# A change to a kernel

A Trainium2 kernel in raw Bass for eight cores. Each change is traced through the code before it is run; then its result is given, and at the end why.

## The inputs

From the reference program:

~~~python
kernel_name = 'mk_sandwich_d1_jaxref_1024_ee7b4f'
~~~

The reference program's inputs, by name, type and shape, before any split over the cores:

~~~text
L0_attn_x: float32 [8, 2048, 1024]
L0_attn_wq: float32 [1024, 1024]
L0_attn_wk: float32 [1024, 1024]
L0_attn_wv: float32 [1024, 1024]
L0_attn_wgq: float32 [1024, 512]
L0_attn_wgk: float32 [1024, 512]
L0_attn_wgv: float32 [1024, 512]
L0_attn_r_out_w: float32 [512, 1024]
L0_attn_gate_local_w: float32 [16, 64]
L0_attn_gate_remote_w: float32 [16, 64]
L0_attn_w_out: float32 [1024, 1024]
L0_ffn_packed_weight: int32 [262144]
L0_ffn_weight_scale: float32 [1]
L0_ffn_bias: float32 [1024]
~~~

## The kernel

This version passes the check below. Parts that the changes do not touch are left out, as marked.

~~~python
import contextlib
import numpy as np
import concourse.bass as bass
import concourse.mybir as mybir
from concourse.bass_utils import run_bass_kernel_spmd
from concourse.alu_op_type import AluOpType as OP
F32 = mybir.dt.float32
BF16 = mybir.dt.bfloat16
I32 = mybir.dt.int32
AF = mybir.ActivationFunctionType
AX = mybir.AxisListType.X
S = 2048
D = 1024
# ... lines 14 to 18 left out
NUNIT = 24
def projection(i):
    return i if i < 8 else i + 4
class Count:
    def __init__(self, sem):
        self.sem = sem
# ... lines 25 to 29 left out
def build_program():
# ... lines 31 to 41 left out
    wout_h = hbm_in("wout", [128, 8, 1024])
# ... lines 43 to 61 left out
    sb = lambda name, shape, dt=F32: es.enter_context(nc.sbuf_tensor(name, shape, dt))
    sem = lambda name: es.enter_context(nc.semaphore(name))
    def generation(*tensors):
        with contextlib.ExitStack() as g:
            return [g.enter_context(nc.sbuf_tensor(*t)) for t in tensors]
# ... lines 67 to 70 left out
    with es:
        ident = sb("identt", [128, 128])
        wg_s = sb("wgs", [128, 8, 32])
        pooled = sb("pooled", [128, 8, 64])
        gkbd = sb("gkbd", [128, 4, 128])
        gvbd = sb("gvbd", [128, 4, 128])
        stage = [sb(f"stage{i}", [128, 512]) for i in range(4)]
        gtmp = sb("gtmp", [128, 32])
        gr_tm = sb("grtm", [128, 16])
        sm = sb("small", [128, 128])
        col = lambda i, n=1: sm[:, i:i + n]
# ... lines 82 to 109 left out
        w_raw, w_sum = (wr0, wr1), (wt0, wt1)
# ... lines 111 to 130 left out
        x_ring, h_tm, vB12 = (xr0, xr1, xr2, xr3), (ht0, ht1), v_sum[3]
        lpT, lp, rst, grT = (lpT0, lpT1), (lp0, lp1), (rst0, rst1), (grT0, grT1)
        xs, mix, remg, z = (xs0, xs1), (mx0, mx1), (rm0, rm1), (z0, z1)
        (U1, U2, U3), (bias_bc, upper, lower, lmask) = region(
            "RU", 1536,
            [(f"U{i}", [128, 512], F32) for i in range(1, 4)],
            [("biasbc", [128, D], F32), ("uppers", [128, 128], I32), ("lowers", [128, 128], F32),
             ("lmasks", [128, 2, 64], F32)])
        ppS = es.enter_context(nc.psum_tensor("ppS", [128, 4, 512], F32))
        psum = [ppS[:, i] for i in range(4)]
        psum += [es.enter_context(nc.psum_tensor(f"pp{i}", [128, 512], F32))[:] for i in range(4, 8)]
# ... lines 142 to 148 left out
        ws_col, eps = col(126), col(127)
        low = col(88)
        unmagic = col(89)
        c_nb2 = 104
        d_id, d_small, d_gw = sem("d_id"), sem("d_small"), sem("d_gw")
        d_x = [sem(f"d_x{i}") for i in range(4)]
        d_wl = [sem(f"d_wl{i}") for i in range(2)]
        d_wr = [sem(f"d_wr{i}") for i in range(2)]
# ... lines 157 to 169 left out
        d_wo = sem("d_wo")
        p_hT, p_gp, p_gkv, p_m = sem("p_hT"), sem("p_gp"), sem("p_gkv"), sem("p_m")
        p_1, p_2, p_3, p_4, p_5, p_6, p_7 = [sem(f"p_{i}") for i in range(1, 8)]
# ... lines 173 to 175 left out
        a_ln, a_rs1, a_hT, a_gp = sem("a_ln"), sem("a_rs1"), sem("a_hT"), sem("a_gp")
        a_u1, a_u2, a_u3, a_c21 = sem("a_u1"), sem("a_u2"), sem("a_u3"), sem("a_c21")
        a_gkv, a_m, a_le, a_lpT, a_grT = (sem("a_gkv"), sem("a_m"), sem("a_le"), sem("a_lpT"),
                                          sem("a_grT"))
# ... lines 180 to 187 stand in the diff
        v_ls, v_lp, v_gr, v_rm = sem("v_ls"), sem("v_lp"), sem("v_gr"), sem("v_rm")
        v_nm, v_p2, v_r, v_mix = sem("v_nm"), sem("v_p2"), sem("v_r"), sem("v_mix")
# ... lines 190 to 200 left out
        def sync_program(E):
            def load_x(t):
                if t >= 4:
                    E.wait_ge(v_h, t - 3)
                E.dma_start(out=x_ring[t % 4][:], in_=x_h[128 * t:128 * (t + 1), :]
                            ).then_inc(d_x[t % 4], 16)
# ... lines 207 to 216 stand in the diff
                                "p c (k n) -> p c k n", n=128)
                            ).then_inc((d_wr if right else d_wl)[slot], 16)
            def load_vB(n, t):
                E.dma_start(out=t[:], in_=wv_h[n]).then_inc(d_vB[n], 16)
            load_x(0)
# ... lines 222 to 257 stand in the diff
            E.dma_start(out=wgv_s[:], in_=wgv_h).then_inc(d_wg, 16)
            E.wait_ge(p_gkv, 2)
            E.dma_start(out=wgqT_s[:], in_=wgqT_h).then_inc(d_wm, 16)
            E.dma_start(out=rout_s[:], in_=rout_h).then_inc(d_wm, 16)
            E.wait_ge(p_3, NUNIT)
            E.wait_ge(v_c11, NUNIT)
            E.wait_ge(v_c22, NUNIT)
            E.wait_ge(v_c12, NUNIT)
# ... lines 266 to 269 left out
            E.dma_start(out=bias_bc[:], in_=bass.AP(bias_h.tensor, 0, [[0, 128], [1, D]])
# ... lines 271 to 276 left out
            for i in range(4):
                E.wait_ge(d_st[i], 16 * (NUNIT + 2))
            for c in range(4):
# ... lines 280 to 288 stand in the diff
                E.dma_start(out=v_ring[T % 4][:], in_=v_d[T]).then_inc(d_v[T % 4], 16)
# ... lines 290 to 296 left out
            def store_rem(bk):
                for mp in range(4):
                    n = 4 * bk + mp
                    E.wait_ge(v_rm, n + 1)
                    E.dma_start(out=rem_d[2 * bk:2 * bk + 2, :, 256 * mp:256 * (mp + 1)
                                          ].rearrange("t p n -> p t n"),
                                in_=rst[n % 2][:]).then_inc(d_rs[n % 2], 16)
            def spread_gates(bk):
# ... lines 305 to 310 left out
                for hp in range(2):
                    E.dma_start(out=grb[bk % 2][64 * hp:64 * hp + 64],
                                in_=bass.AP(gr_d.tensor, 4096 * bk + 1024 * hp,
# ... lines 314 to 316 left out
            for bk in range(8):
                if 1 <= bk < 7:
                    store_rem(bk - 1)
# ... lines 320 to 325 stand in the diff
                        load_k(T)
# ... lines 327 to 374 left out
        def tensor_program(E):
            def transpose_h(t):
                E.wait_ge(v_h, t + 1)
                if t:
                    E.wait_ge(a_hT, 2 * t)
                for half in range(2):
                    for r in range(4):
                        c = 4 * half + r
                        i = E.matmul(psum[6 + half][:, 128 * r:128 * (r + 1)],
                                     h_tm[t % 2][:, 128 * c:128 * (c + 1)], ident[:],
                                     is_transpose=True, start=True, stop=True)
                    i.then_inc(p_hT, 1)
            def factors(u, p):
                P, r = divmod(u, 12)
                block = lambda tb, kh: hfm[:, 2 * P + tb, 4 * kh:4 * kh + 4]
# ... lines 390 to 397 left out
            def wait_weights(u, p):
# ... lines 399 to 408 left out
                if p in (1, 2):
                    E.wait_ge(d_wl[i % 2], 16 * (i // 2 + 1))
                elif p == 3:
                    E.wait_ge(d_wr[i % 2], 16 * (i // 2 + 1))
                else:
                    E.wait_ge(g_t, 4 * i + {5: 1, 6: 2, 7: 3, 4: 4}[p])
            def product(u, p, bank, start, done):
                wait_weights(u, p)
                a, b = factors(u, p)
                r = u % 12
                for k in range(4):
                    if r >= 8:
                        j = r - 8
                        i = E.matmul(bank, a[:, k, 128 * j:128 * (j + 1)], b[:, k],
                                     start=start and k == 0, stop=(k == 3),
                                     skip_group_check=True)
                    else:
                        i = E.matmul(bank, b[:, k], a[:, k], start=start and k == 0,
                                     stop=(k == 3), skip_group_check=True)
                i.then_inc(done, 1)
            def piece(u, p, bank, j, done):
# ... lines 430 to 433 left out
                                 stop=(j == 3 and k == 3), skip_group_check=True)
# ... lines 435 to 475 stand in the diff
                E.wait_ge(a_hT, 2 * j + 2)
                for n in range(2):
                    if j == 0:
                        E.wait_ge(d_wl[n], 16)
                    piece(n, 1, bank_x(n), j, p_1)
                    if n == 0 and j < 3:
                        transpose_h(j + 1)
                    piece(n, 2, bank_z(n), j, p_2)
            for t in range(4, 8):
                transpose_h(t)
            def latents():
                E.wait_ge(d_wg, 32)
                E.wait_ge(v_pool, 16)
                E.wait_ge(a_hT, 32)
                for bank, w in ((6, wgk_s), (7, wgv_s)):
                    for c in range(4):
                        for k in range(8):
                            i = E.matmul(psum[bank][:, 64 * c:64 * c + 64],
# ... lines 494 to 496 left out
            def fold():
                E.wait_ge(d_wm, 32)
                E.wait_ge(a_gkv, 4)
                for ib in range(8):
                    if ib >= 2:
                        E.wait_ge(a_m, ib - 1)
                    for c in range(4):
                        i = E.matmul(psum[4 + ib % 2][:, 128 * c:128 * (c + 1)],
                                     wgqT_s[:, c, 128 * ib:128 * (ib + 1)], gkbd[:, c],
                                     start=True, stop=True)
                    i.then_inc(p_m, 1)
            def folded_values(c):
# ... lines 509 to 523 stand in the diff
            E.wait_ge(v_c11, NUNIT)
            fold()
            def latent_scores(t):
# ... lines 527 to 530 left out
                for k in range(8):
                    h = hfm[:, t // 4, k, 128 * (t % 4):128 * (t % 4) + 128]
# ... lines 533 to 542 stand in the diff
                bk = t // 2
# ... lines 544 to 546 left out
                for c, rows in enumerate(chunks(bk)):
                    i = E.matmul(psum[5][0:rows, 128 * c:128 * (c + 1)],
# ... lines 549 to 554 left out
                E.matmul(psum[3][0:16, 0:128], gr_tm[:], ident[:],
                         is_transpose=True, start=True, stop=True).then_inc(p_grT, 1)
            def remote(bk, mp):
                n = 4 * bk + mp
                if mp == 0:
                    E.wait_ge(a_lpT, 2 * bk + 2)
                if n >= 2:
                    E.wait_ge(v_rm, n - 1)
                bank = psum[6 + n % 2]
                rows = chunks(bk)
                for ml in range(2):
                    out = bank[:].rearrange("p (t m n) -> p t m n", t=2, m=2)[:, :, ml]
                    for c, r in enumerate(rows):
                        m = 2 * mp + ml
                        i = E.matmul(out, Gp[0:r, c, 128 * m:128 * (m + 1)], lpT[bk % 2][0:r, c],
                                     start=(c == 0), stop=(c == len(rows) - 1))
                i.then_inc(p_r, 1)
            E.wait_ge(a_m, 8)
# ... lines 573 to 587 stand in the diff
                t, q = divmod(d, ND)
                if d:
                    E.wait_ge(a_exp, 4 * d)
                else:
                    E.wait_ge(a_gp, 8)
# ... lines 593 to 606 left out
            def transpose_p(d, pair):
# ... lines 608 to 613 left out
                for hi in range(2):
                    for s in range(0 if t else 1, 2):
                        i = E.matmul(psum[4][:, 256 * hi + 128 * s:256 * hi + 128 * (s + 1)],
# ... lines 617 to 619 left out
            def values(d):
# ... lines 621 to 628 left out
                elif d % 2 == 0:
                    E.wait_ge(v_mix, d // 2)
                for pair in range(2):
# ... lines 632 to 634 left out
                    for term in range(max(0, 1 - t), 3 if t >= 2 else 2):
                        for hi in range(2):
# ... lines 637 to 639 left out
                            i = E.matmul(psum[5][64 * hi:64 * hi + 64,
# ... lines 641 to 646 left out
            def out_proj(w, half, *ks):
                for k in ks:
                    if k == 0:
                        E.wait_ge(v_mix, 2 * w + 1)
# ... lines 651 to 657 stand in the diff
                    wo = (wo_b if k >= 4 else wo_a)[:, k % 4, 512 * half:512 * (half + 1)]
                    i = E.matmul(psum[6], mix[w % 2][:, k], wo, start=(k == 0), stop=(k == 7))
                    if k == 7:
                        i.then_inc(p_w, 1)
            def transpose_k(e, half):
# ... lines 663 to 668 left out
                for r in range(4):
                    c = 4 * half + r
                    i = E.matmul(psum[7][:, 128 * r:128 * (r + 1)], u[:, 128 * c:128 * (c + 1)],
                                 ident[:], is_transpose=True, start=True, stop=True)
                i.then_inc(p_kT, 1)
            def ffn(f, half):
# ... lines 675 to 679 left out
                for ic in range(8):
                    i = E.matmul(psum[7], kT[:, ic], tern[:, ic, 512 * half:512 * (half + 1)],
# ... lines 682 to 712 left out
        def vector_program(E):
            step = Count(v_step)
            def chained(instr):
                E.wait_ge(v_step, step.inc(instr))
# ... lines 717 to 721 left out
            E.memset(eps, 1.0e-5).then_inc(v_eps, 1)
# ... lines 723 to 725 left out
            E.memset(gvbd[:], 0.0).then_inc(v_zero, 1)
            def statistics(t):
                xr = x_ring[t % 4]
                E.wait_ge(d_x[t % 4], 16 * (t // 4 + 1))
                if t:
                    E.wait_ge(v_var1, t)
                bn(0, xr, 0)
                bn(0, xr, 1).then_inc(v_st1, 1)
            def variance(t):
# ... lines 735 to 737 left out
                aggregate(0).then_inc(v_var1, 1)
            def normalise(t):
                E.wait_ge(a_rs1, t + 1)
                chained(E.scalar_tensor_tensor(col(c_nb), col(c_mv), -1.0, col(c_rs), OP.mult,
                                               OP.mult))
                if t >= 2:
                    E.wait_ge(p_hT, 2 * (t - 1))
                E.tensor_scalar(h_tm[t % 2][:], x_ring[t % 4][:], col(c_rs), col(c_nb), OP.mult,
                                OP.add).then_inc(v_h, 1)
            def ln1(t):
                statistics(t)
                variance(t)
                normalise(t)
            def pool(t):
                E.wait_ge(a_hT, 2 * t + 2)
                j = t % 4
# ... lines 754 to 780 stand in the diff
                    E.wait_ge(a_hT, 2 * (8 * P + 4 + j) + 2)
                    if P:
                        E.wait_ge(p_7 if n == 3 else p_5, 12)
                    a21 = hfm[:, 2 * P + 1, 0:4, cols]
                    if n == 1:
                        E.tensor_tensor(h_sum[0][:, :, cols], a21, hfm[:, 2 * P + 1, 4:8, cols], OP.add
                                        ).then_inc(v_s1, 1)
                    else:
                        E.tensor_tensor(h_sum[2][:, :, cols], hfm[:, 2 * P, 0:4, cols], a21, OP.subtract
                                        ).then_inc(v_s3, 1)
            def scale(u):
                return 0.125 if u % 12 < 4 else 1.0
            def block_11(u):
                E.wait_ge(p_2, u + 1)
                E.wait_ge(a_u1, u + 1)
                if u:
                    E.wait_ge(d_st[0], 16 * u)
                E.scalar_tensor_tensor(stage[0][:], psum[3 if u == 1 else 4], scale(u), U1[:],
                                       OP.mult, OP.add).then_inc(v_c11, 1)
            def block_22(u):
                E.wait_ge(p_5, u + 1)
                E.wait_ge(a_u3, u + 1)
                if u:
                    E.wait_ge(d_st[2], 16 * u)
                E.scalar_tensor_tensor(stage[2][:], psum[2 + u % 2], scale(u), U3[:],
                                       OP.mult, OP.add).then_inc(v_c22, 1)
            def block_12(u):
                E.wait_ge(p_3, u + 1)
                E.wait_ge(a_u2, u + 1)
                if u:
                    E.wait_ge(d_st[3], 16 * u)
                E.scalar_tensor_tensor(stage[3][:], psum[2 + u % 2], scale(u), U2[:],
                                       OP.mult, OP.add).then_inc(v_c12, 1)
            statistics(0)
            for t in range(8):
                variance(t)
# ... lines 817 to 845 stand in the diff
            def unpack(n):
# ... lines 847 to 852 left out
            E.wait_ge(p_3, NUNIT)
            E.tensor_copy(MW[:, :, 0:32], wg_s[:]).then_inc(v_wgc, 1)
            E.wait_ge(d_small, 80)
            chained(E.tensor_scalar(ws_col, ws_col, 1.0 / 127.0, None, OP.mult))
            def latent_shift(t):
                bk, b = t // 2, t % 2
                o, w = off(bk), width(bk)
# ... lines 860 to 866 stand in the diff
                chained(E.reduce_max(col(c_mx, 8), every.rearrange("p (n h) -> p h n", h=8), axis=AX))
                if t >= 2:
                    E.wait_ge(p_lpT, t - 1)
                E.tensor_tensor(lp[b][:, 0:w].rearrange("p (n h) -> p n h", h=8),
                                every.rearrange("p (n h) -> p n h", h=8),
                                bass.AP(sm, c_mx, [[128, 128], [0, w // 8], [1, 8]]),
                                OP.subtract).then_inc(v_ls, 1)
            def latent_norm(t):
# ... lines 875 to 877 left out
                chained(E.tensor_scalar(gtmp[:], gtmp[:], 1.0, None, OP.add))
                E.reciprocal(gl_s[:, t], gtmp[:, 16:32])
                if t:
                    E.wait_ge(p_grT, t)
                E.reciprocal(gr_tm[:], gtmp[:, 0:16]).then_inc(v_gr, 1)
                probs = lp[b][:, 0:w]
                chained(E.reduce_sum(col(c_sum, 8), probs.rearrange("p (n h) -> p h n", h=8), axis=AX))
                chained(E.reciprocal(col(c_sum, 8), col(c_sum, 8)))
                view = probs.rearrange("p (n h) -> p n h", h=8)
                E.tensor_tensor(view, view, bass.AP(sm, c_sum, [[128, 128], [0, w // 8], [1, 8]]),
                                OP.mult).then_inc(v_lp, 1)
            def gate_remote(bk, mp):
                n = 4 * bk + mp
                E.wait_ge(p_r, n + 1)
                if mp == 0:
                    E.wait_ge(d_grb[bk % 2], 32 * (bk // 2 + 1))
                if n >= 2:
                    E.wait_ge(d_rs[n % 2], 16 * (n // 2))
                E.tensor_tensor(rst[n % 2][:],
                                psum[6 + n % 2].rearrange("p (t n) -> p t n", t=2),
                                grb[bk % 2][:, :, 256 * mp:256 * (mp + 1)], OP.mult
                                ).then_inc(v_rm, 1)
            for t in range(NT):
                latent_shift(t)
                latent_norm(t)
                if t < 4:
# ... lines 904 to 910 stand in the diff
                t = d // ND
                heads = ppS[:, 2 * pair:2 * pair + 2]
                every = bass.AP(upper, 0, [[128, 128], [0, 2], [1, 128]])
                oldest = heads[:, :, 0:128] if t >= 2 else bass.AP(sm, 88, [[128, 128], [0, 2],
                                                                            [0, 128]])
                E.wait_ge(p_sc, 4 * d + 2 * pair + 2)
                chained(E.copy_predicated(heads[:, :, 256:384], every, oldest))
                E.reduce_max(col(c_nm + 4 * (d % 2) + 2 * pair, 2),
                             heads[:, :, 128 if t else 256:384], axis=AX, negate=True
                             ).then_inc(v_nm, 1)
            def factor(d):
# ... lines 922 to 926 left out
                chained(E.reciprocal(col(c, 4), col(c_l + 4 * (d % 2), 4)))
                E.tensor_tensor(col(c, 4), col(c, 4), gl_s[:, t, 4 * q:4 * q + 4], OP.mult
                                ).then_inc(v_r, 1)
            def newest(d, pair):
                E.wait_ge(a_pt, 2 * d + pair + 1)
                E.wait_ge(p_pv, d)
                E.tensor_tensor(P2[pair][:], PT[pair][:, :, 1],
                                bass.AP(lower, 0, [[128, 128], [0, 2], [1, 128]]), OP.mult
# ... lines 935 to 945 left out
            def residual(e):
# ... lines 947 to 952 left out
                E.scalar_tensor_tensor(y1[e % 3][:], ao[e % 2][:], col(c_rs + 1), xs[e % 2][:],
                                       OP.mult, OP.add).then_inc(v_y1, 1)
# ... lines 955 to 959 left out
            def quantize(e):
# ... lines 961 to 966 left out
                E.tensor_scalar(u[:], u[:], col(c_s), MAGIC, OP.mult, OP.add).then_inc(v_k, 1)
                E.tensor_scalar(col(c_fsc + e % 2), col(c_d), ws_col, None, OP.mult)
            def ffn_out(f, half):
# ... lines 970 to 973 left out
                E.scalar_tensor_tensor(z[f % 2][:, hs], psum[7], col(c_fsc + f % 2),
                                       bias_bc[:, hs], OP.mult, OP.add).then_inc(v_z, 1)
            for d in range(ND * (NT + 4)):
# ... lines 977 to 1015 left out
                if q == 3 and second:
                    E.wait_ge(v_z, 2 * f + 2)
                    bn(3, z[f % 2], 0)
                    chained(bn(3, z[f % 2], 1))
# ... lines 1020 to 1025 left out
                if t == 0:
                    gate_remote(6 + q // 2, 2 * (q % 2))
                    gate_remote(6 + q // 2, 2 * (q % 2) + 1)
        def scalar_program(E):
            lns = Count(a_ln)
            def rsqrt(c, done):
                E.wait_ge(a_ln, lns.inc(E.activation(col(c_rs + c), col(c_mv + 2 * c + 1), AF.Ln,
                                                     bias=eps)))
                E.activation(col(c_rs + c), col(c_rs + c), AF.Exp, scale=-0.5).then_inc(done, 1)
            def rs1(t):
                E.wait_ge(v_var1, t + 1)
                if t:
                    E.wait_ge(v_h, t)
                rsqrt(0, a_rs1)
            def hT_out(t):
                for half in range(2):
                    E.wait_ge(p_hT, 2 * t + half + 1)
                    E.copy(hfm[:, t // 4, 4 * half:4 * half + 4, 128 * (t % 4):128 * (t % 4) + 128],
                           psum[6 + half][:].rearrange("p (k n) -> p k n", n=128)
                           ).then_inc(a_hT, 1)
            def scale(u):
                return 0.125 if u % 12 < 4 else 1.0
            def partial(u, out, done, taken, freed):
# ... lines 1049 to 1060 stand in the diff
                E.wait_ge(done, u + 1)
                if r >= 8:
                    out = v_d[8 * P + 4 * rows + r - 8, :, 512 * half:512 * (half + 1)]
                    src = stage[n][:]
                else:
                    tb = 2 * P + rows
                    out = (k_d if r >= 4 else q_d)[4 * tb:4 * tb + 4, :, 4 * half + r % 4
# ... lines 1068 to 1106 stand in the diff
                    E.wait_ge(p_gkv, j + 1)
                    for hp in range(2):
                        rows = slice(64 * hp, 64 * hp + 64)
# ... lines 1110 to 1115 stand in the diff
                    E.copy(MW[:, ib, 32:544].rearrange("p (n h) -> p h n", h=8),
                           psum[4 + ib % 2][:].rearrange("p (h n) -> p h n", n=64)
                           ).then_inc(a_m, 1)
            def folded_values_out(c):
                for half in range(2):
# ... lines 1121 to 1132 stand in the diff
            store(NUNIT - 1, 3, v_c12)
            fold_out()
            def latent_exp(t):
                w = width(t // 2)
                E.wait_ge(v_ls, t + 1)
                E.activation(gtmp[:], gtmp[:], AF.Exp, scale=-1.0).then_inc(a_le, 1)
                E.activation(lp[t % 2][:, 0:w], lp[t % 2][:, 0:w], AF.Exp, scale=0.125
                             ).then_inc(a_le, 1)
            def latents_T_out(t):
# ... lines 1142 to 1148 left out
                if full:
                    i = E.copy(dst[:, 0:full, 128 * b:128 * b + 128],
                               psum[5][:, 0:128 * full].rearrange("p (c n) -> p c n", n=128))
                if full < len(rows):
                    i = E.copy(dst[0:64, full, 128 * b:128 * b + 128],
                               psum[5][0:64, 128 * full:128 * full + 128])
                i.then_inc(a_lpT, 1)
                E.wait_ge(p_grT, t + 1)
                if bk >= 2:
                    E.wait_ge(d_gr[bk % 2], 16 * (bk // 2))
# ... lines 1159 to 1166 stand in the diff
            def exps(d, pair):
                n = 256 if d >= ND else 128
                for hi in range(2):
# ... lines 1170 to 1173 left out
                    E.activation(Pb[d % 2][:, j, 256 - n:256], ppS[:, j, 384 - n:384],
                                 AF.Exp, bias=col(c_nm + 4 * (d % 2) + j),
                                 accum_out=col(c_l + 4 * (d % 2) + j)).then_inc(a_exp, 1)
            def p_out(d, pair):
# ... lines 1178 to 1180 left out
                src = psum[4].rearrange("p (h s n) -> p h s n", s=2, n=128)
                if d >= ND:
                    E.copy(PT[pair][:], src).then_inc(a_pt, 1)
                else:
                    E.copy(PT[pair][:, :, 1], src[:, :, 1]).then_inc(a_pt, 1)
            def attn_out(w, half):
# ... lines 1187 to 1189 left out
                E.copy(ao[w % 2][:, 512 * half:512 * (half + 1)], psum[6]).then_inc(a_ao, 1)
            def kT_out(e, half):
# ... lines 1192 to 1194 left out
                E.activation(kT[:, 4 * half:4 * half + 4],
                             psum[7].rearrange("p (c n) -> p c n", n=128), AF.Identity,
                             bias=unmagic).then_inc(a_kT, 1)
            for d in range(ND * (NT + 4)):
# ... lines 1199 to 1221 left out
                if q == 1 and third:
# ... lines 1223 to 1225 left out
                    E.activation(yo[g % 2][:], z[g % 2][:], AF.Identity, scale=col(c_rs + 3),
                                 bias=col(c_nb + 3)).then_inc(a_n4, 1)
# ... lines 1228 to 1234 left out
        def gpsimd_program(E):
            def weight_sums(i):
                slot = i % 2
                b11, b21, b12, b22 = [w_raw[slot][:, c] for c in range(4)]
                t1, t2, t3, t4 = [w_sum[slot][:, c] for c in range(4)]
                E.wait_ge(d_wl[slot], 16 * (i // 2 + 1))
                E.wait_ge(d_wr[slot], 16 * (i // 2 + 1))
                if i >= 2:
                    E.wait_ge(p_3, projection(i - 2) + 1)
# ... lines 1244 to 1248 left out
                E.tensor_tensor(t4, b21, t2, OP.subtract).then_inc(g_t, 1)
            def value_weight_sums():
# ... lines 1251 to 1256 stand in the diff
                E.wait_ge(g_tv, 1)
                E.tensor_tensor(t2, vB22[:], t1, OP.subtract).then_inc(g_tv, 1)
                E.tensor_tensor(t3, vB22[:], vB12[:], OP.subtract).then_inc(g_tv, 1)
                E.wait_ge(g_tv, 3)
                E.tensor_tensor(t4, vB21[:], t2, OP.subtract).then_inc(g_tv, 1)
            def sums(P):
                for j in range(4):
                    cols = slice(128 * j, 128 * (j + 1))
                    E.wait_ge(v_s1, 4 * P + j + 1)
                    if P:
                        E.wait_ge(p_6, 12)
                    E.tensor_tensor(h_sum[1][:, :, cols], h_sum[0][:, :, cols], hfm[:, 2 * P, 0:4, cols],
                                    OP.subtract).then_inc(g_s2, 1)
                for j in range(4):
                    cols = slice(128 * j, 128 * (j + 1))
                    E.wait_ge(g_s2, 4 * P + j + 1)
                    if P:
                        E.wait_ge(p_3, 12)
                    E.tensor_tensor(h_sum[3][:, :, cols], hfm[:, 2 * P, 4:8, cols], h_sum[1][:, :, cols],
                                    OP.subtract).then_inc(g_s4, 1)
            def unpack(n):
# ... lines 1278 to 1280 left out
                if n == 0:
                    E.wait_ge(p_3, NUNIT)
# ... lines 1283 to 1291 stand in the diff
            weight_sums(8)
            weight_sums(9)
            sums(1)
# ... lines 1295 to 1298 left out
            for d in range(ND * (NT + 4)):
                t, q = divmod(d, ND)
                n = 256 if t else 128
                if d < NSLOT:
                    E.wait_ge(v_r, d + 1)
                    for j in range(4):
                        i = E.tensor_scalar(Pb[d % 2][:, j, 256 - n:256], Pb[d % 2][:, j, 256 - n:256],
                                            col(c_r + 4 * (d % 2) + j), None, OP.mult)
# ... lines 1307 to 1382 left out
~~~

## The check

Each version is built for the chip and then run in the instruction-level simulator with its race detector on. The run must end, and the outputs must be finite and agree with the reference within bounds. A version can fail by a data race, a semaphore race, a deadlock, NaN or inf, wrong values, a read of memory that it has not written, or a refusal by the build. The simulator fills memory that was never written with NaN and refuses most reads of bytes that still belong to an earlier tile.

## Change 1, to the kernel above

~~~diff
--- before.py
+++ after.py
@@ -180,8 +180,8 @@
         a_exp, a_pt, a_ao, a_rs2 = sem("a_exp"), sem("a_pt"), sem("a_ao"), sem("a_rs2")
         a_rs3, a_kT, a_rs4, a_n4 = sem("a_rs3"), sem("a_kT"), sem("a_rs4"), sem("a_n4")
         v_st1 = sem("v_st1")
-        v_step, v_var1, v_h, v_pool, v_wg = (sem("v_step"), sem("v_var1"), sem("v_h"),
-                                             sem("v_pool"), sem("v_wg"))
+        v_step, v_var1, v_h, v_pool = sem("v_step"), sem("v_var1"), sem("v_h"), sem("v_pool")
+        v_gl, v_gr2 = sem("v_gl"), sem("v_gr2")
         v_eps, v_zero, v_wgc = sem("v_eps"), sem("v_zero"), sem("v_wgc")
         v_c11, v_c22, v_c12, v_s1, v_s3 = (sem("v_c11"), sem("v_c22"), sem("v_c12"), sem("v_s1"),
                                            sem("v_s3"))
@@ -207,10 +207,10 @@
             def load_w(i, right):
                 m, slot = i % 4, i % 2
                 if i >= 2:
-                    E.wait_ge(p_3, projection(i - 2) + 1)
+                    E.wait_ge(p_3 if right else p_2, projection(i - 2) + 1)
                     E.wait_ge(g_t, 4 * (i - 2) + 4)
                     if i < 6:
-                        E.wait_ge(v_wg, i - 1)
+                        E.wait_ge(v_gr2 if right else v_gl, i - 1)
                 E.dma_start(out=w_raw[slot][:, 2 * right:2 * right + 2],
                             in_=(wk_h if i // 4 % 2 else wq_h)[m][:, 2 * right:2 * right + 2
                                                                    ].rearrange(
@@ -222,36 +222,42 @@
             E.dma_start(out=ident[:], in_=ident_h).then_inc(d_id, 16)
             load_w(0, 0)
             load_x(1)
+            load_x(2)
             load_w(1, 0)
-            load_x(2)
             load_x(3)
+            load_x(4)
+            load_x(5)
             load_w(0, 1)
-            for t in range(4, 8):
-                load_x(t)
-            load_w(1, 1)
+            load_x(6)
+            load_x(7)
             E.dma_start(out=gwl_s[:], in_=bass.AP(gwl_h.tensor, 0, [[0, 128], [1, D]])
                         ).then_inc(d_gw, 16)
             E.dma_start(out=gwr_s[:], in_=bass.AP(gwr_h.tensor, 0, [[0, 128], [1, D]])
                         ).then_inc(d_gw, 16)
+            load_w(1, 1)
             E.dma_start(out=ws_col, in_=bass.AP(ws_h.tensor, 0, [[0, 128], [1, 1]])
                         ).then_inc(d_small, 16)
             for t in range(8, 12):
                 load_x(t)
+            load_w(2, 0)
             load_vB(1, vB21)
             load_vB(3, vB22)
-            for i in range(2, 8):
+            load_w(3, 0)
+            load_w(2, 1)
+            load_w(4, 0)
+            load_x(12)
+            load_w(3, 1)
+            load_x(13)
+            load_w(5, 0)
+            load_x(14)
+            load_w(4, 1)
+            load_x(15)
+            load_vB(0, vB11)
+            load_vB(2, vB12)
+            for i in range(6, 16):
                 load_w(i, 0)
-                load_w(i, 1)
-                if i < 4:
-                    load_x(8 + 2 * i)
-                    load_x(9 + 2 * i)
-                if i == 5:
-                    E.wait_ge(v_wg, 4)
-                    load_vB(0, vB11)
-                    load_vB(2, vB12)
-            for i in range(8, 16):
-                load_w(i, 0)
-                load_w(i, 1)
+                load_w(i - 1, 1)
+            load_w(15, 1)
             E.wait_ge(p_3, projection(15) + 1)
             E.wait_ge(g_t, 64)
             E.dma_start(out=wgk_s[:], in_=wgk_h).then_inc(d_wg, 16)
@@ -280,9 +286,11 @@
                 E.dma_start(out=Gp[:, c], in_=bass.AP(g_d.tensor, 16 * 1024 * c,
                                                       [[1024, 16], [65536, 8], [1, 1024]])
                             ).then_inc(d_gp, 16)
-            E.wait_ge(p_m, 8)
-            E.dma_start(out=wo_a[:], in_=wout_h[:, 0:4]).then_inc(d_wo, 16)
-            E.dma_start(out=wo_b[:], in_=wout_h[:, 4:8]).then_inc(d_wo, 16)
+            def load_wout(k):
+                if k == 0:
+                    E.wait_ge(p_m, 8)
+                E.dma_start(out=(wo_b if k >= 4 else wo_a)[:, k % 4], in_=wout_h[:, k]
+                            ).then_inc(d_wo, 16)
             def load_k(T):
                 E.dma_start(out=k_ring[T % 4][:], in_=k_d[T]).then_inc(d_k[T % 4], 16)
             def load_v(T):
@@ -320,6 +328,9 @@
                 spread_gates(bk)
                 if bk in (1, 3, 5):
                     load_pk((bk + 1) // 2)
+                if 2 <= bk < 6:
+                    load_wout(2 * bk - 4)
+                    load_wout(2 * bk - 3)
                 if bk == 1:
                     E.wait_ge(p_lsc, 4)
                     for T in range(3):
@@ -435,41 +446,54 @@
                 if j == 3:
                     i.then_inc(done, 1)
             def bank_x(u):
-                return psum[u % 2]
+                return psum[(0, 1, 5)[u % 3]]
             def bank_y(u):
                 return psum[2 + u % 2]
             def bank_z(u):
                 return psum[3 if u == 1 else 4]
+            def product_1(u):
+                if u >= 3:
+                    E.wait_ge(a_c21, u - 2)
+                product(u, 1, bank_x(u), True, p_1)
+            def product_2(u):
+                E.wait_ge(v_c11, u)
+                product(u, 2, bank_z(u), True, p_2)
+            def product_3(u):
+                E.wait_ge(v_c22, u + 1)
+                product(u, 3, bank_y(u), False, p_3)
             def product_4(u):
                 E.wait_ge(a_u3, u + 1)
                 product(u, 4, bank_x(u), False, p_4)
-            def product_3(u):
-                E.wait_ge(v_c22, u + 1)
-                product(u, 3, bank_y(u), False, p_3)
-            def unit(u):
-                if u >= 2:
-                    E.wait_ge(a_c21, u - 1)
-                    product(u, 1, bank_x(u), True, p_1)
-                if u:
-                    product_4(u - 1)
+            def product_5(u):
                 if u >= 2:
                     E.wait_ge(v_c12, u - 1)
                 elif u == 1:
                     E.wait_ge(v_c11, 2)
                 product(u, 5, bank_y(u), True, p_5)
-                if u:
-                    product_3(u - 1)
+            def product_6(u):
                 E.wait_ge(a_u1, u + 1)
                 product(u, 6, bank_x(u), False, p_6)
+            def product_7(u):
+                E.wait_ge(a_u2, u + 1)
+                product(u, 7, bank_x(u), False, p_7)
+            def step(u):
+                if u != 1:
+                    product_5(u)
+                if u:
+                    product_4(u - 1)
+                    product_3(u - 1)
+                if 3 <= u < 7:
+                    transpose_h(2 * u + 3)
+                product_6(u)
+                if u == 0:
+                    product_5(1)
+                elif u < NUNIT - 1:
+                    product_2(u + 1)
+                product_7(u)
+                if u < NUNIT - 2:
+                    product_1(u + 2)
                 if 2 <= u < 6:
                     transpose_h(2 * u + 4)
-                if u >= 2:
-                    E.wait_ge(v_c11, u)
-                    product(u, 2, bank_z(u), True, p_2)
-                E.wait_ge(a_u2, u + 1)
-                product(u, 7, bank_x(u), False, p_7)
-                if 2 <= u < 6:
-                    transpose_h(2 * u + 5)
             E.wait_ge(d_id, 16)
             transpose_h(0)
             for j in range(4):
@@ -509,15 +533,14 @@
                 for half in range(2):
                     n = 2 * c + half
                     if n == 0:
-                        E.wait_ge(a_c21, NUNIT)
-                        E.wait_ge(v_c12, NUNIT)
-                    if n >= 3:
-                        E.wait_ge(a_gp, n - 2)
-                    E.matmul(psum[n % 3], gvbd[:, c], rout_s[:, c, 512 * half:512 * (half + 1)],
+                        E.wait_ge(a_gkv, 4)
+                    if n >= 2:
+                        E.wait_ge(a_gp, n - 1)
+                    E.matmul(psum[6 + n % 2], gvbd[:, c], rout_s[:, c, 512 * half:512 * (half + 1)],
                              start=True, stop=True).then_inc(p_gp, 1)
             for n in range(NUNIT):
-                unit(n)
-                if n == 22:
+                step(n)
+                if n == 21:
                     latents()
             product_4(NUNIT - 1)
             product_3(NUNIT - 1)
@@ -533,10 +556,10 @@
                     i = E.matmul(psum[4][:, 0:n], h, MW[:, k, 32 - off(bk):32 - off(bk) + n],
                                  start=(k == 0), stop=(k == 7))
                 if bk == 7:
-                    E.wait_ge(a_gp, 8)
+                    E.wait_ge(v_c12, NUNIT)
                     for k in range(8):
                         h = hfm[:, t // 4, k, 128 * (t % 4):128 * (t % 4) + 128]
-                        i = E.matmul(psum[t - 14][:, 0:32], h, MW[:, k, 0:32],
+                        i = E.matmul(psum[t - 12][:, 0:32], h, MW[:, k, 0:32],
                                      start=(k == 0), stop=(k == 7))
                 i.then_inc(p_lsc, 1)
             def transpose_latents(t):
@@ -573,15 +596,21 @@
             E.wait_ge(v_wgc, 1)
             for t in range(NT):
                 latent_scores(t)
-                if t < 4:
-                    folded_values(t)
-                if t == 4:
+                if t < 2:
+                    folded_values(2 * t)
+                    folded_values(2 * t + 1)
+                if t == 5:
                     E.wait_ge(d_gp, 64)
-                if t >= 4:
+                    remote(0, 0)
+                    remote(0, 1)
+                if t >= 6:
                     remote((t - 4) // 2, 2 * (t % 2))
                 if t:
                     transpose_latents(t - 1)
-                if t >= 4:
+                if t == 5:
+                    remote(0, 2)
+                    remote(0, 3)
+                if t >= 6:
                     remote((t - 4) // 2, 2 * (t % 2) + 1)
             transpose_latents(NT - 1)
             def scores(d):
@@ -651,7 +680,7 @@
                         if w or half:
                             E.wait_ge(a_ao, 2 * w + half)
                         else:
-                            E.wait_ge(d_wo, 32)
+                            E.wait_ge(d_wo, 128)
                             E.wait_ge(v_rm, 32)
                     if k == 4:
                         E.wait_ge(v_mix, 2 * w + 2)
@@ -754,27 +783,26 @@
                 E.reduce_sum(pooled[:, :, 4 * t:4 * t + 4],
                              hfm[:, t // 4, :, 128 * j:128 * (j + 1)].rearrange(
                                  "p k (s q) -> p k s q", q=32), axis=AX).then_inc(v_pool, 1)
-            def gate_weights(m):
-                E.wait_ge(d_wl[m % 2], 16 * (m // 2 + 1))
-                E.wait_ge(d_wr[m % 2], 16 * (m // 2 + 1))
-                E.wait_ge(*((v_wg, m) if m else (d_gw, 32)))
-                for right in range(2):
-                    block = w_raw[m % 2][:, 2 * right:2 * right + 2].rearrange(
-                        "p a k n -> p (a k) n")
-                    p = 4 * right + m
-                    for side, gw in ((0, gwr_s), (1, gwl_s)):
-                        gview = bass.AP(gw, 128 * p, [[D, 128], [0, 8], [1, 128]])
-                        chained(E.tensor_tensor(prod[:], block, gview, OP.mult))
-                        heads = prod[:].rearrange("p k (h d) -> p k h d", d=64)
-                        if side == 0:
-                            i = E.reduce_sum(bass.AP(wg_s, p, [[256, 128], [32, 8], [8, 2]]), heads,
-                                             axis=AX)
-                        else:
-                            i = E.reduce_sum(wg_s[:, :, 16 + 2 * p:18 + 2 * p], heads, axis=AX)
-                        if side and right:
-                            i.then_inc(v_wg, 1)
-                        else:
-                            chained(i)
+            def gate_weights(m, right):
+                E.wait_ge((d_wr if right else d_wl)[m % 2], 16 * (m // 2 + 1))
+                if m == 0 and right == 0:
+                    E.wait_ge(d_gw, 32)
+                elif right:
+                    E.wait_ge(v_gl, m + 1)
+                else:
+                    E.wait_ge(v_gr2, m)
+                block = w_raw[m % 2][:, 2 * right:2 * right + 2].rearrange("p a k n -> p (a k) n")
+                p = 4 * right + m
+                for side, gw in ((0, gwr_s), (1, gwl_s)):
+                    gview = bass.AP(gw, 128 * p, [[D, 128], [0, 8], [1, 128]])
+                    chained(E.tensor_tensor(prod[:], block, gview, OP.mult))
+                    heads = prod[:].rearrange("p k (h d) -> p k h d", d=64)
+                    if side == 0:
+                        chained(E.reduce_sum(bass.AP(wg_s, p, [[256, 128], [32, 8], [8, 2]]), heads,
+                                             axis=AX))
+                    else:
+                        E.reduce_sum(wg_s[:, :, 16 + 2 * p:18 + 2 * p], heads, axis=AX
+                                     ).then_inc(v_gr2 if right else v_gl, 1)
             def sums(P, n):
                 for j in range(4):
                     cols = slice(128 * j, 128 * (j + 1))
@@ -817,29 +845,43 @@
                 if t < 7:
                     statistics(t + 1)
                 normalise(t)
-                if t in (4, 5):
-                    block_11(t - 4)
             sums(0, 1)
+            block_11(0)
             sums(0, 3)
+            block_11(1)
             for n in range(NUNIT):
                 if n < 2:
-                    for t in range(4 * n, 4 * n + 4):
-                        pool(t)
+                    pool(4 * n)
+                    pool(4 * n + 1)
                 if 2 <= n < 6:
-                    for t in (2 * n + 4, 2 * n + 5):
-                        ln1(t)
+                    ln1(2 * n + 4)
                 if n < 4:
-                    gate_weights(n)
-                if 3 <= n < 7:
-                    pool(2 * n + 2)
-                    pool(2 * n + 3)
+                    gate_weights(n, 0)
+                elif n == 4:
+                    pool(8)
+                    pool(9)
+                elif n == 5:
+                    pool(11)
                 if n:
                     block_12(n - 1)
                 if n == 11:
                     sums(1, 1)
-                if n >= 2:
-                    block_11(n)
+                if n < 4:
+                    gate_weights(n, 1)
+                elif n < 6:
+                    ln1(2 * n + 5)
+                    pool(2 * n + 2)
+                if 0 < n < NUNIT - 1:
+                    block_11(n + 1)
                 block_22(n)
+                if n < 2:
+                    pool(4 * n + 2)
+                    pool(4 * n + 3)
+                elif n < 4:
+                    ln1(2 * n + 5)
+                elif n == 6:
+                    for t in range(13, 16):
+                        pool(t)
                 if n == 11:
                     sums(1, 3)
             block_12(NUNIT - 1)
@@ -860,7 +902,7 @@
                 E.wait_ge(p_lsc, t + 1)
                 if t:
                     E.wait_ge(a_le, 2 * t)
-                E.tensor_copy(gtmp[:], psum[4 if bk < 7 else t - 14][:, 0:32])
+                E.tensor_copy(gtmp[:], psum[4 if bk < 7 else t - 12][:, 0:32])
                 seen = psum[4][:, o + w - 64:o + w]
                 chained(E.tensor_tensor(seen, seen, lmask[:, b], OP.add))
                 every = psum[4][:, o:o + w]
@@ -904,7 +946,10 @@
                     unpack(t)
                 elif t >= 6:
                     unpack(t - 2)
-                if t >= 4:
+                if t == 5:
+                    for mp in range(4):
+                        gate_remote(0, mp)
+                if t >= 6:
                     gate_remote((t - 4) // 2, 2 * (t % 2))
                     gate_remote((t - 4) // 2, 2 * (t % 2) + 1)
             def shift(d, pair):
@@ -1049,12 +1094,14 @@
                 E.wait_ge(done, u + 1)
                 if u:
                     E.wait_ge(freed, u)
-                E.activation(out[:], psum[u % 2], AF.Copy, scale=scale(u)).then_inc(taken, 1)
+                E.activation(out[:], psum[(0, 1, 5)[u % 3]], AF.Copy, scale=scale(u)
+                             ).then_inc(taken, 1)
             def block_21(u):
                 E.wait_ge(p_4, u + 1)
                 if u:
                     E.wait_ge(d_st[1], 16 * u)
-                E.activation(stage[1][:], psum[u % 2], AF.Copy, scale=scale(u)).then_inc(a_c21, 1)
+                E.activation(stage[1][:], psum[(0, 1, 5)[u % 3]], AF.Copy, scale=scale(u)
+                             ).then_inc(a_c21, 1)
             def store(u, n, done):
                 P, r = divmod(u, 12)
                 rows, half = int(n in (1, 2)), int(n in (2, 3))
@@ -1068,39 +1115,6 @@
                                                    ].rearrange("t p n -> p t n")
                     src = stage[n][:].rearrange("p (t n) -> p t n", n=128)
                 E.dma_start(out=out, in_=src).then_inc(d_st[n], 16)
-            E.wait_ge(v_eps, 1)
-            E.activation(col(90), eps, AF.Ln)
-            rs1(0)
-            for t in range(8):
-                if t < 4:
-                    rs1(t + 1)
-                hT_out(t)
-                if t in (3, 4):
-                    partial(t - 3, U1, p_1, a_u1, v_c11)
-                if t in (4, 5):
-                    store(t - 4, 0, v_c11)
-                if 3 <= t < 6:
-                    rs1(t + 2)
-            for n in range(NUNIT):
-                if 2 <= n < 6:
-                    rs1(2 * n + 4)
-                if n >= 2:
-                    partial(n, U1, p_1, a_u1, v_c11)
-                if 2 <= n < 6:
-                    rs1(2 * n + 5)
-                if n:
-                    block_21(n - 1)
-                    store(n - 1, 1, a_c21)
-                    store(n - 1, 2, v_c22)
-                    store(n - 1, 3, v_c12)
-                partial(n, U2, p_6, a_u2, v_c12)
-                if 2 <= n < 6:
-                    hT_out(2 * n + 4)
-                if n >= 2:
-                    store(n, 0, v_c11)
-                partial(n, U3, p_7, a_u3, v_c22)
-                if 2 <= n < 6:
-                    hT_out(2 * n + 5)
             def latents_out():
                 E.wait_ge(v_zero, 1)
                 for j, dst in ((0, gkbd), (1, gvbd)):
@@ -1110,6 +1124,43 @@
                         E.activation(dst[rows, :, 64 * hp:64 * hp + 64],
                                      psum[6 + j][rows, 0:256].rearrange("p (c n) -> p c n", n=64),
                                      AF.Copy, scale=1.0 / 32.0).then_inc(a_gkv, 1)
+            E.wait_ge(v_eps, 1)
+            E.activation(col(90), eps, AF.Ln)
+            rs1(0)
+            for t in range(8):
+                if t < 7:
+                    rs1(t + 1)
+                hT_out(t)
+                if t == 3:
+                    partial(0, U1, p_1, a_u1, v_c11)
+            store(0, 0, v_c11)
+            partial(1, U1, p_1, a_u1, v_c11)
+            store(1, 0, v_c11)
+            for n in range(NUNIT):
+                if 2 <= n < 6:
+                    rs1(2 * n + 4)
+                if n:
+                    block_21(n - 1)
+                    store(n - 1, 1, a_c21)
+                    store(n - 1, 2, v_c22)
+                if 3 <= n < 7:
+                    hT_out(2 * n + 3)
+                if n:
+                    store(n - 1, 3, v_c12)
+                partial(n, U2, p_6, a_u2, v_c12)
+                if 4 <= n < 6:
+                    rs1(2 * n + 5)
+                if 0 < n < NUNIT - 1:
+                    store(n + 1, 0, v_c11)
+                partial(n, U3, p_7, a_u3, v_c22)
+                if n < NUNIT - 2:
+                    partial(n + 2, U1, p_1, a_u1, v_c11)
+                if 2 <= n < 4:
+                    rs1(2 * n + 5)
+                if 2 <= n < 6:
+                    hT_out(2 * n + 4)
+                if n == 21:
+                    latents_out()
             def fold_out():
                 for ib in range(8):
                     E.wait_ge(p_m, ib + 1)
@@ -1121,12 +1172,11 @@
                     n = 2 * c + half
                     E.wait_ge(p_gp, n + 1)
                     E.wait_ge(d_st[n % 4], 16 * (NUNIT + n // 4))
-                    E.copy(stage[n % 4][:], psum[n % 3]).then_inc(a_gp, 1)
+                    E.copy(stage[n % 4][:], psum[6 + n % 2]).then_inc(a_gp, 1)
                     E.wait_ge(a_gp, n + 1)
                     E.dma_start(out=g_d[2 * c:2 * c + 2, :, 512 * half:512 * (half + 1)
                                         ].rearrange("h n o -> (h n) o"), in_=stage[n % 4][:]
                                 ).then_inc(d_st[n % 4], 16)
-            latents_out()
             block_21(NUNIT - 1)
             store(NUNIT - 1, 1, a_c21)
             store(NUNIT - 1, 2, v_c22)
@@ -1159,8 +1209,9 @@
                 E.copy(grT[bk % 2][:, b], psum[3][0:16, 0:128]).then_inc(a_grT, 1)
             for t in range(NT):
                 latent_exp(t)
-                if t < 4:
-                    folded_values_out(t)
+                if t < 2:
+                    folded_values_out(2 * t)
+                    folded_values_out(2 * t + 1)
                 if t:
                     latents_T_out(t - 1)
             latents_T_out(NT - 1)
@@ -1251,6 +1302,7 @@
                 t1, t2, t3, t4 = [t[:] for t in v_sum]
                 E.wait_ge(v_h, NT)
                 E.wait_ge(p_hT, 2 * NT)
+                E.wait_ge(v_gr2, 4)
                 for n in range(4):
                     E.wait_ge(d_vB[n], 16)
                 E.tensor_tensor(t1, vB12[:], vB11[:], OP.subtract).then_inc(g_tv, 1)
@@ -1283,9 +1335,10 @@
                 E.tensor_copy(out, pk_t[:]).then_inc(g_pk, 1)
                 E.wait_ge(g_pk, n + 1)
                 E.tensor_scalar(out, out, 1.0, None, OP.subtract).then_inc(g_tern, 1)
+            E.wait_ge(v_h, 7)
             weight_sums(0)
+            sums(0)
             weight_sums(1)
-            sums(0)
             for i in range(2, 8):
                 weight_sums(i)
             value_weight_sums()
~~~

### Trace

1. The diff, in order.
- Semaphores: `v_wg` goes; `v_gl` and `v_gr2` come.
- `load_w`: left halves wait on `p_2`/`v_gl`, right halves on `p_3`/`v_gr2`.
- Sync: new order of `x_ring`, `w_raw` and `vB` loads; `v_wg` 4 before vB11/vB12 goes.
- `load_wout`: eight DMAs on `d_wo`, placed in the `bk` loop; the consumer waits for 128.
- `bank_x`: psum 0, 1, 5 by `u % 3` instead of 0, 1. `unit` becomes `step`.
- `folded_values`: banks 6/7 instead of 0 to 2; `latents()` after step 21.
- `latent_scores` at `bk == 7`: gate columns to `psum[t - 12]`, banks 2/3; wait is `v_c12`.
- `remote(0, *)` moves to t = 5; two folded values per t.
- Vector: `gate_weights(m, right)`, reordered LN, pool and blocks, same moves for `gate_remote`.
- Scalar: reads follow `(0, 1, 5)`; `latents_out` runs at n == 21; stores and rs1 reordered.
- GpSimd: `v_h` 7 first, `sums(0)` before `weight_sums(1)`, `v_gr2` 4 in the value sums.

2. Left weight reuse. `load_w(2, 0)` waits `p_2` 1, `g_t` 4, `v_gl` 1. Readers of a left half are products 1 and 2, the weight sums and the left gate pass. Product 1(u) is issued at step u-2 and product 2(u) at step u-1, and the Trainium skill (TensorE page) states that matmuls complete in program order, so `p_2` covers product 1. Right halves: product 3, `g_t`, `v_gr2`. Closed.

3. Does the queue order deadlock in the prefix? x4 needs `v_h` 1 and x5 needs `v_h` 2; neither needs `load_w(0, 1)`. Of the weight loads PE needs only `d_wl[0]`, `d_wl[1]` there. Scalar at t = 3 waits `p_1` 1, which follows `hT_out(3)`. `store(0, 0)` waits `v_c11` 1, given by `block_11(0)` after `sums(0, 1)`, which needs `a_hT` 16, already issued by Scalar. `partial(1, U1)` then frees `block_11(1)`. Closed.

4. Main loop, early trips. Step 0: 5(0), 6(0), 5(1), 7(0), 1(2). 1(2) needs `load_w(2, 0)`, whose `v_gl` 1 comes from `gate_weights(0, 0)` ahead of `block_22(0)`. Step 1: 1(3) needs `load_w(3, 0)` with `v_gl` 2 from vector n = 1 and `g_t` 8 from `weight_sums(1)`; present. Step 2: 1(4) needs `g_t` 12, which needs `load_w(2, 1)`, queued ahead of `load_w(4, 0)`. Then x12 waits `v_h` 9 from `ln1(8)`, vector n = 2. Step 3: `transpose_h(9)` waits `v_h` 10; `ln1(9)` at the end of vector n = 2 waits on `rs1(9)`, after `partial(4, U1)`, after 1(4). No cycle.

5. Trips 4 to 6. `ln1(13)` at n = 4 waits `p_hT` 24, transpose 11, issued before 6(4); `rs1(13)` follows `partial(4, U2)`, which needs 6(4), whose `a_u1` 5 came at Scalar n = 2. `pool(12)` waits `a_hT` 26, `hT_out(12)` at the end of Scalar n = 4. `transpose_h(15)` is at step 6, `hT_out(15)` at n = 6, pools 13 to 15 after. Order closes.

6. Is vB11/vB12 loaded over bytes the gate pass still reads? The loads follow `load_x(15)`, which waits `v_h` 12, given by `ln1(11)` at the end of vector n = 3, after `gate_weights(3, 1)` on the same FIFO engine. The aliasing lines are left out, but that order stands in for the old `v_wg` 4.

7. `bank_x` inside the loop: u and u+3 share a bank; `product_1(u)` waits `a_c21` u-2, meaning `block_21(u-3)` is complete. u = 3: waits 1, bank 0. u = 23: waits 21, bank 5 after u = 20. Closed inside the loop.

8. The last trip and bank 5. `bank_x(23)`: 23 % 3 = 2, bank 5. Its final reader is `block_21(NUNIT - 1)`: `E.activation(stage[1][:], psum[(0, 1, 5)[u % 3]]`, after `p_4` 24. PE after product_4(23) runs product_3(23), waits `v_c11` 24, then `fold()`, whose ib = 1 writes `psum[4 + ib % 2]` = `psum[5]` with `start=True`. Is `a_c21` 24 waited anywhere between?
- `product_3(23)` waits `v_c22` 24: `block_22(23)` depends on `a_u3` 24 and `d_st[2]` 368, both issued by Scalar before `block_21(23)`.
- `v_c11` 24: `block_11(23)`, vector n = 22.
- `d_wm` 32: sync waits `p_gkv` 2, from `latents()` after step 21.
- `a_gkv` 4: `latents_out()` at Scalar n = 21, before `block_21(23)`.
- `a_m` is waited only from ib = 2.
The fold is printed whole, and no line between `product_3` and it is left out. So the PE write and the ScalarE read of bank 5 are unordered. Before the change the banks were 0/1 for `block_21` and 4/5 for the fold, which kept them apart. The skill's PSUM page makes such an overlap a bank collision as well.

9. Could value weights order it? `wait_weights` for u = 23 is partly left out, but product 3(23) is issued after product 4(23), and `block_21(23)` waits on `d_st[1]` 368 and `p_4` 24 alone; a weight wait has no reason to depend on that evacuation, and GpSimd's value sums end earlier. The finding stays.

10. Banks 2/3 at t = 14, 15. `latent_scores(15)` puts gates in `psum[3][:, 0:32]`; `transpose_latents(14)`, later in that PE trip, writes `psum[3][0:16, 0:128]`. The reader, `latent_shift(15)`, comes on the vector queue after `latent_norm(14)`, which gives the `v_gr` a transpose would need. Its waits are left out in part, so this is a second suspicion of the same kind, not a proof.

11. `folded_values` in banks 6/7 waits `a_gkv` 4, then `a_gp` n-1, two behind: closed. `remote(0, 0)` in bank 6 waits `d_gp` 64, which follows the stores of the copied folds. `remote(0, 2)` waits `v_rm` 1, from vector t = 5; `latent_norm(5)` there needs `p_grT` 5, from `transpose_latents(4)`, issued between. No cycle.

12. `d_wo` 128 equals eight DMAs of 16, issued at bk = 2 to 5 as indices 0 to 7: 2·bk-4 gives 0, 2, 4, 6. Closed.

13. Ranking: step 8 holds on every schedule as a missing order, and nothing earlier in the run deadlocks or reads unwritten bytes in the printed code. Step 10 would come later. The forecast is a data race, first on PSUM bank 5 between the fold's second trip and the last `block_21`.

Verdict before the run: it fails with a data race (chance of passing: 5 in 100).

### Result

The version failed with a data race.

~~~text
PsumBankConflict: PSUM bank conflict (core 0): Activation READ(pp5) and the earlier PE WRITE(pp5) both use PSUM bank 5, partitions 0-31, and nothing orders them: the earlier instruction is PE instruction #918 and engine Activation is only synchronized with PE instructions through #908.
Prior Instruction I-1429 :  PE Matmult out=[dt.float32@pp5_set+128:[[512, 128], [1, 128]]] in=[dt.float32@gkbd_set+128:[[512, 128], [1, 128]], dt.float32@wgqTs_set+1152:[[4096, 128], [1, 128]]] start_tensor_calc=True stop_tensor_calc=True tile_size=(128, 128) tile_position=(0, 0) 
Current Instruction I-9036 : ACT Activation out=[dt.float32@stage1_set:[[512, 128], [1, 512]]] in=[dt.float32@pp5_set:[[512, 128], [1, 512]], 0, 1, 0] func=ActivationFunctionType.Copy  update:S[a_c21]++1
~~~

## Trying a fix

Step 8 found it: PE #918, I-1429, is the fold's `ib == 1` write of `psum[5]`; I-9036 is `block_21(23)`. PE needs `a_c21` at `NUNIT` before that write. Step 10's bank 3 gates likely share the slip with `transpose_latents(14)`; banks 0/1 are free again.

~~~diff
--- before.py
+++ after.py
@@ -523,4 +523,6 @@
                 E.wait_ge(a_gkv, 4)
                 for ib in range(8):
+                    if ib == 1:
+                        E.wait_ge(a_c21, NUNIT)
                     if ib >= 2:
                         E.wait_ge(a_m, ib - 1)
@@ -560,5 +562,5 @@
                     for k in range(8):
                         h = hfm[:, t // 4, k, 128 * (t % 4):128 * (t % 4) + 128]
-                        i = E.matmul(psum[t - 12][:, 0:32], h, MW[:, k, 0:32],
+                        i = E.matmul(psum[t - 14][:, 0:32], h, MW[:, k, 0:32],
                                      start=(k == 0), stop=(k == 7))
                 i.then_inc(p_lsc, 1)
@@ -903,5 +905,5 @@
                 if t:
                     E.wait_ge(a_le, 2 * t)
-                E.tensor_copy(gtmp[:], psum[4 if bk < 7 else t - 12][:, 0:32])
+                E.tensor_copy(gtmp[:], psum[4 if bk < 7 else t - 14][:, 0:32])
                 seen = psum[4][:, o + w - 64:o + w]
                 chained(E.tensor_tensor(seen, seen, lmask[:, b], OP.add))
~~~

`block_21(23)` needs `p_4` 24 and earlier stores, never the fold, so the wait cannot close a cycle. It also covers every Scalar read of banks 0 and 1, which makes them safe for the last gate columns, away from the transposes in bank 3. The remaining risk lies in left-out aliases: `latents()` now runs a step earlier, and the weight loads behind `p_gkv` may overwrite bytes still in use. Chance of passing: 77 in 100.

The patched version passed the check.

The pass confirms that `a_c21` at `NUNIT` orders the fold's bank 5 write, so the patch cures the fault; it was not run on a chip. The fold's ib = 1 now waits for the last `block_21`, which gives up that overlap. Whether the gate columns had to return to banks 0 and 1 stays unsettled, since that part of the patch was not tested alone. The `v_c12` wait beside it stayed.

## Why change 1 failed

The rule is from the Trainium skill's PSUM page: two engines on one bank and quadrant must be ordered. Before the change the products' banks 0 and 1 kept the last evacuation clear of the fold, with no wait needed. That page measures wrong reads and a hardware error where two such accesses overlap in time, so the missing order matters on a chip too.

The trace in hindsight. Step 8 decided it and holds.

Step 2 is false in "product 1(u) is issued at step u-2 and product 2(u) at step u-1": units 0 and 1 run both as `piece` calls before step 0, and `load_w(2, 0)` waits on unit 0. Its conclusion survives, since each `piece` of product 1 precedes that of product 2.

Step 9 leans on left-out lines of `wait_weights`; the message confirms that nothing orders the pair. Step 10 also rests on left-out waits and stays unsettled, since its overlap was not run on its own. The patched version does not have it: the gate columns go to `psum[t - 14]`, banks 0 and 1, after the fold's wait for `a_c21` 24, which covers every `block_21` read.

To carry over. When a change rotates a PSUM accumulator over an extra bank, find the next phase's first write to that bank and check that some wait before it covers the last evacuation, here `block_21(NUNIT - 1)`.
